# A change to a kernel

A Trainium2 kernel in raw Bass. Each change is traced through the code before it is run; then its result is given, and at the end why.

## The inputs

From the reference program:

~~~python
kernel_name = 'mk_conv_preact_d4_conv_nchw2048_r4_1588b6'
~~~

The reference program's inputs, by name, type and shape:

~~~text
x: float32 [4, 512, 16, 32]
L0_conv_gate_w: float32 [8, 512]
L0_conv_w1: float32 [8, 1024, 512]
L0_conv_w2: float32 [8, 512, 1024]
L0_conv_w3: float32 [8, 1024, 512]
L1_conv_w3: float32 [512, 1, 3]
L1_conv_w7: float32 [512, 1, 7]
L1_conv_w15: float32 [512, 1, 15]
L1_conv_w_mix: float32 [32, 96]
L2_conv_w3: float32 [512, 1, 3]
L2_conv_w7: float32 [512, 1, 7]
L2_conv_w15: float32 [512, 1, 15]
L2_conv_w_mix: float32 [32, 96]
L3_conv_w3: float32 [512, 1, 3]
L3_conv_w7: float32 [512, 1, 7]
L3_conv_w15: float32 [512, 1, 15]
L3_conv_w_mix: float32 [32, 96]
~~~

## The kernel

This version passes the check below. Parts that the changes do not touch are left out, as marked.

~~~python
import concourse.bass as bass
from concourse import mybir
from contextlib import ExitStack
from dataclasses import dataclass
P = 128
BATCH, SEQ, D, F, E = 4, 512, 512, 1024, 8
QUARTERS = SEQ // P
TILES = BATCH * QUARTERS
TOKENS = BATCH * SEQ
TOP_K = 2
KD = D // P
KF = F // P
HALF = KF // 2
# ... lines 14 to 16 left out
FIRST_BLOCKS = 3
MAX_BLOCKS = (TOP_K * TOKENS + E * (P - 1)) // P + FIRST_BLOCKS - 1
COLUMNS = MAX_BLOCKS + 1
GATE_AT, GATE_WIDTH = 24, 56
FOUND, FOUND_TIMES = 6, 21
# ... lines 22 to 27 left out
GROUPS = D // HD
# ... lines 29 to 31 left out
GROUP_SIZE = GROUP * D
# ... lines 33 to 92 left out
TILE_SLOT = {1: 0, 3: 0, 2: 1, 4: 2, 0: 2, 5: 3, 7: 4, 6: 4}
# ... lines 94 to 128 left out
def build(nc, x, gate_wT, w13T, w2T, taps, mixT, out):
    f32, f32r, i32, u32 = mybir.dt.float32, mybir.dt.float32r, mybir.dt.int32, mybir.dt.uint32
    ALU, ACT, AX = mybir.AluOpType, mybir.ActivationFunctionType, mybir.AxisListType
    acc = nc.dram_tensor("acc", [TOKENS + P, D], f32).ap()
    filters = nc.dram_tensor("filters", [QUARTERS, HD, ROW_OF_FILTERS], f32).ap()
    with ExitStack() as ctx:
        def sb(name, shape, dt=f32):
            return ctx.enter_context(nc.sbuf_tensor(name, shape, dt))
        def sem(name):
            return ctx.enter_context(nc.semaphore(name))
        ident = sb("ident", [P, P])
        group_mean = sb("group_mean", [P, P])
        whole = sb("whole", [P, P])
        y_row = sb("y_row", [P, D])
# ... lines 143 to 146 left out
        lasting = Lasting(ident, group_mean, whole, y_row, to_row, put, row_value, table, sem("filters_out"), sem("up_done"),
                          sem("down_done"), sem("w13_ok"), sem("w2_ok"), sem("added"), sem("sp_passed"), sem("pair_end_ok"))
# ... lines 149 to 152 left out
class Lasting:
    ident: object
# ... lines 155 to 164 left out
    w13_ok: object
# ... lines 166 to 169 left out
def last_block_of(eng, table, e, following=0):
    return eng.value_load(table[0:1, bass.ds(e, 1)], min_val=0, max_val=MAX_BLOCKS - 1 - following)
# ... lines 172 to 174 left out
def experts_part(nc, block, lasting_ctx, x, gate_wT, w13T, w2T, acc, taps, mixT, filters, lasting):
    f32, f32r, i32, u32 = mybir.dt.float32, mybir.dt.float32r, mybir.dt.int32, mybir.dt.uint32
    ALU, ACT, AX = mybir.AluOpType, mybir.ActivationFunctionType, mybir.AxisListType
    ident, group_mean, y_row, to_row, put, row_value, table = (
        lasting.ident, lasting.group_mean, lasting.y_row, lasting.to_row, lasting.put, lasting.row_value, lasting.table)
    filters_out, up_done, down_done, w13_ok, w2_ok, added, sp_passed = (
        lasting.filters_out, lasting.up_done, lasting.down_done, lasting.w13_ok, lasting.w2_ok, lasting.added, lasting.sp_passed)
    x_rows = x.rearrange("b (p q) h w -> b p q (h w)", q=QUARTERS)
    x_tokens = x.rearrange("b t h w -> (b t) (h w)")
    normal = nc.dram_tensor("normal", [TOKENS, D], f32).ap()
    normal_rows = normal.rearrange("(b p q) n -> b p q n", b=BATCH, q=QUARTERS)
    with ExitStack() as ctx:
        def sb(name, shape, dt=f32):
            return ctx.enter_context(nc.sbuf_tensor(name, shape, dt))
        def ps(name, shape):
            return ctx.enter_context(nc.psum_tensor(name, shape, f32))
        def sem(name):
            return lasting_ctx.enter_context(nc.semaphore(name))
        front = sb("front", [P, 2 * KD * 2 * F + KD * P], f32r)
        w13_hi, w13_lo = (front[:, n * KD * 2 * F:(n + 1) * KD * 2 * F].rearrange("p (k t n) -> p k t n", k=KD, t=2) for n in range(2))
        xT_hi = front[:, 2 * KD * 2 * F:].rearrange("p (k n) -> p k n", k=KD)
        rows = sb("rows", [P, TILES, D])
# ... lines 197 to 201 left out
        w13_raw = sb("w13_raw", [P, KD, 2, F])
        w2_raw = sb("w2_raw", [P, KF, D])
        with ExitStack() as early:
            late_xT = early.enter_context(nc.sbuf_tensor("late_xT", [P, 2, KD, SEQ], f32))
        w2_hi = sb("w2_hi", [P, KF, D], f32r)
        w2_lo = sb("w2_lo", [P, KF, D], f32r)
        with ExitStack() as early:
            tables = early.enter_context(nc.sbuf_tensor("tables", [P, 2 * KF * P], f32))
        hT_hi = sb("hT_hi", [P, KF, P], f32r)
        hT_lo = sb("hT_lo", [P, KF, P], f32r)
        xT_lo = sb("xT_lo", [P, KD, P], f32r)
        block_row = sb("block_row", [P, D])
# ... lines 214 to 217 left out
        gate_sb = sb("gate_sb", [P, KD, GATE_WIDTH])
        with ExitStack() as early:
            found = early.enter_context(nc.sbuf_tensor("found", [P, BATCH, QUARTERS, FOUND], f32r))
            row_stats = early.enter_context(nc.sbuf_tensor("row_stats", [P, FIRST_BLOCKS, 4], f32))
# ... lines 222 to 231 left out
        gate_xT = [early_w2.rearrange("p (s k n) -> p s k n", s=2, k=KD)[:, b] for b in range(2)] + [late_xT[:, b] for b in range(2)]
        first_place = w2_lo[:, :, :].rearrange("p k n -> p (k n)").rearrange("p (n i s) -> p n i s", n=2, s=P)
        at_block = [late_rows[:, j * TILES * COLUMNS:(j + 1) * TILES * COLUMNS].rearrange("p (i c) -> p i c", i=TILES) for j in range(TOP_K)]
        rest = TOP_K * TILES * COLUMNS
        slot_row, late_from_here = (late_rows[:, rest + n * P:rest + (n + 1) * P] for n in range(2))
# ... lines 237 to 242 stand in the diff
        row_id = sb("row_id", [P, COLUMNS])
        no_row = sb("no_row", [P, COLUMNS])
        bn = sb("bn", [P, BATCH, QUARTERS, 6])
        mv = sb("mv", [P, BATCH, 2])
        gmv = sb("gmv", [P, BATCH, 2])
        dev = sb("dev", [P, 2, BATCH])
        lane_stats = sb("lane_stats", [P, BATCH, 2])
        spread = sb("spread", [P, 3, BATCH])
        first_row = sb("first_row", [P, FIRST_BLOCKS], i32)
        ids = sb("ids", [P, TILES])
        pad_id = sb("pad_id", [P, 1])
# ... lines 254 to 259 stand in the diff
        from_here = silu[:, 0:P]
        gate_sum = silu[:, P:P + E]
        gate_total = silu[:, P + E:P + 2 * E]
        mean_gate = silu[:, 2 * P:2 * P + BATCH * E].rearrange("p (b e) -> p b e", e=E)
        nblocks = sb("nblocks", [P, 4, E])
# ... lines 265 to 272 left out
        xT_ps = ps("xT_ps", [P, 512])
        gate_ps = ps("gate_ps", [P, 2, 512])
        up_ps = ps("up_ps", [P, 2, 512])
        hT_ps = ps("hT_ps", [P, KF, P])
        y_ps = ps("y_ps", [P, 512])
# ... lines 278 to 298 left out
        logits = sem("logits")
        first_mask_ok = sem("first_mask_ok")
        first_ranks = sem("first_ranks")
        first_place_ok = sem("first_place_ok")
        first_found = sem("first_found")
# ... lines 304 to 309 stand in the diff
        table_ready = sem("table_ready")
        found_block_ok = sem("found_block_ok")
        routed = sem("routed")
        values_done = sem("values_done")
        route_ok = sem("route_ok")
        fetch_ok = sem("fetch_ok")
        put_ok = sem("put_ok")
        normal_out = sem("normal_out")
        w13_in = [sem(f"w13_in{k}") for k in range(KD)]
        w2_in = [sem(f"w2_in{k}") for k in range(2)]
        w13_hi_ok = sem("w13_hi_ok")
        w2_hi_ok = sem("w2_hi_ok")
        row_in = sem("row_in")
        xT_done = sem("xT_done")
        xT_hi_ok = sem("xT_hi_ok")
        xT_ok = sem("xT_ok")
        silu_ok = sem("silu_ok")
        hidden_ok = sem("hidden_ok")
        hT_done = sem("hT_done")
        hT_hi_ok = sem("hT_hi_ok")
        hT_ok = sem("hT_ok")
# ... lines 331 to 340 left out
        def first_bank(n):
            return y_ps if n == 2 else hT_ps[:, n * HALF:(n + 1) * HALF, :].rearrange("p k n -> p (k n)")
        def by_group(q):
            return filters[q, :, q * HD:q * HD + CHUNKS * P // HD * 2 * LAGS].rearrange("r (a n) -> r a n", n=2 * LAGS)
        def load_w13(eng, e, k):
            eng.dma_start(w13_raw[:, k], w13T[bass.ds(e, 1), k].rearrange("o p t n -> (o p) t n"))\
               .then_inc(w13_in[k], 16)
        def load_w2(eng, e, half):
            k = slice(half * KF // 2, (half + 1) * KF // 2)
            eng.dma_start(w2_raw[:, k], w2T[bass.ds(e, 1), :, k].rearrange("o p t n -> (o p) t n"))\
               .then_inc(w2_in[half], 16)
        def later_blocks(eng, new_expert, body, after_first):
            eng.wait_ge(table_ready, 1)
            last = last_block_of(eng, table, 0)
            with eng.If(last > FIRST_BLOCKS - 1):
                with eng.Fori(FIRST_BLOCKS, last + 1) as g:
# ... lines 357 to 366 left out
        @block.sync
        def _(sp):
            for b in range(BATCH):
                sp.dma_start(rows[:, b * QUARTERS:(b + 1) * QUARTERS, 0:D], x_rows[b]).then_inc(x_in[b], 16)
            for k in range(KD):
# ... lines 372 to 379 stand in the diff
            sp.wait_ge(normal_out, 16 * BATCH)
# ... lines 381 to 386 stand in the diff
                    if k >= 2:
                        sp.wait_ge(w13_in[k - 2], 16 * (e + 1))
                    load_w13(sp, e, k)
                for half in range(2):
                    sp.wait_ge(w2_ok, (e - 1) * 2 + half + 1)
                    sp.wait_ge(w13_in[KD - 2 + half], 16 * (e + 1))
                    load_w2(sp, e, half)
                for i in range(2):
                    wait_apart(sp, filter_ok, e * 2 + (i - 1), sp_passed)
                    for q in range(QUARTERS):
                        sp.dma_start(by_group(q)[:, bass.ds(e * 8 + (4 * i - 8), P // HD)],
                                     filter_sb[:, i].rearrange("p s n -> p (s n)")).then_inc(filters_out, 16)
        @block.gpsimd
        def _(pool):
            steps = [0]
            def step(ins):
                steps[0] += 1
                ins.then_inc(pool_step, 1)
                pool.wait_ge(pool_step, steps[0])
            step(nc.gpsimd.memset(ident[:, :], 0.0))
            step(nc.gpsimd.affine_select(out=ident[:, :], in_=ident[:, :], compare_op=ALU.not_equal, fill=1.0,
# ... lines 408 to 430 left out
                                allow_small_or_imprecise_dtypes=True))
            step(nc.gpsimd.iota(rev[:, :], pattern=[[-1, E]], base=E, channel_multiplier=0,
                                allow_small_or_imprecise_dtypes=True))
            step(nc.gpsimd.iota(thresholds[:, :], pattern=[[P, TILES]], base=0, channel_multiplier=0,
                                allow_small_or_imprecise_dtypes=True))
# ... lines 436 to 444 stand in the diff
                nc.gpsimd.tensor_copy(fetch[:, :], from_row[:, at]).then_inc(fetch_ok, 1)
                wait_apart(pool, fetch_ok, g - (FIRST_BLOCKS - 1), passed)
                gather(fetch[:, 0:1], normal)
            def add_block(g):
                pool.wait_ge(acc_ready, 16)
                wait_apart(pool, added, 16 * (g + 1), y_free)
                nc.gpsimd.tensor_copy(put[:, :], to_row[:, bass.ds(g + 1, 1)]).then_inc(put_ok, 1)
                wait_apart(pool, put_ok, g + 1, passed)
                wait_apart(pool, y_ok, g + 1 + FREE, passed)
                pool.indirect_dma_start(
                    out=acc[:, :], out_offset=bass.IndirectOffsetOnAxis(put[:, 0:1].bitcast(u32), 0),
                    in_=y_row[:, :], in_offset=None, compute_op=ALU.add).then_inc(added, 16)
# ... lines 457 to 472 stand in the diff
                           x.rearrange("b (p a) h w -> (b p) (a h w)", a=TOKENS // P)).then_inc(acc_ready, 16)
            pool.wait_ge(route_ok, 1)
            pool.wait_ge(xT_done, FIRST_BLOCKS)
            fetch_rows(FIRST_BLOCKS)
            pool.wait_ge(values_ok, 1)
            add_block(0)
            def body(e, g, first):
                pool.wait_ge(xT_done, g + 1)
                fetch_rows(g + 1)
                add_block(g - 2)
            later_blocks(pool, lambda e, g: None, body, lambda e, g: None)
            g = last_block_of(pool, table, E - 1)
            add_block(g - 1)
            add_block(g)
            pool.wait_ge(added, 16 * (g + 2))
            pool.wait_ge(row_in, 16 * (g + 2))
        @block.scalar
        def _(act):
            act.sem_inc(y_ok, FREE)
            act.dma_start(gate_sb[:, :, :], gate_wT).then_inc(gate_in, 16)
            def copy_gate_xT(b):
                for k in range(KD):
                    act.wait_ge(gxT_ps, KD * b + k + 1)
                    nc.scalar.activation(gate_xT[b][:, k, :], gate_banks[k], ACT.Copy).then_inc(gxT_sb, 1)
            act.wait_ge(pool_step, 2)
            nc.scalar.activation(spread[:, 1, 0:1], ident[:, 0:1], ACT.Sqrt)
# ... lines 499 to 501 left out
            nc.scalar.activation(logits_T[:, :], xT_ps[:, :], ACT.Copy).then_inc(logits_T_ok, 1)
            act.wait_ge(rooted, 1)
            nc.scalar.activation(spread[:, 1, :], spread[:, 0, :], ACT.Sqrt).then_inc(rooted, 1)
            def split_w13(e, g0, chunks=range(KD)):
                for k in chunks:
                    act.wait_ge(w13_in[k], 16 * (e + 1))
# ... lines 508 to 517 stand in the diff
            def after_first(e, g0):
                split_w2(e, g0)
                if not isinstance(e, int):
                    for i in range(2):
                        act.wait_ge(product_ok, e * 2 + (i - 1))
                        nc.scalar.activation(filter_sb[:, i, 0].bitcast(f32r), filter_sb[:, i, 1], ACT.Copy).then_inc(filter_hi_ok, 1)
            def xT_high(g):
                act.wait_ge(xT_done, g + 1)
                nc.scalar.activation(xT_hi[:, :, :].rearrange("p a n -> p (a n)"), xT_ps[:, :], ACT.Copy).then_inc(xT_hi_ok, 1)
# ... lines 527 to 530 left out
            def weigh_y(g):
                act.wait_ge(down_done, g + 1 + FREE)
                act.wait_ge(y_free, g + 1)
                nc.scalar.activation(y_row[:, :], y_ps[:, :], ACT.Copy,
                                     scale=row_value[:, bass.ds(g + 1, 1)]).then_inc(y_ok, 1)
            def silu_of(g):
                act.wait_ge(up_done, KD * (g + 1))
                if not isinstance(g, int) or g:
                    act.wait_ge(hidden_ok, g)
                nc.scalar.activation(silu[:, :].rearrange("p (a n) -> p a n", a=2), gate_ps[:, :, :], ACT.Silu).then_inc(silu_ok, 1)
            def normalise(b):
                act.wait_ge(scales_ok, 1)
                r = rows[:, b * QUARTERS:(b + 1) * QUARTERS, 0:D]
# ... lines 544 to 549 left out
            def load_silu():
                nc.scalar.activation(spread[:, 0, 0:1], spread[:, 0, 0:1], ACT.Silu)
            split_w13(0, 0)
            for b in range(PAIR):
                normalise(b)
# ... lines 555 to 564 stand in the diff
            nc.scalar.activation(best[:, 3, :], best[:, 2, :], ACT.Exp).then_inc(exped, 1)
            load_silu()
            silu_of(1)
            xT_high(2)
            act.wait_ge(down_done, 1 + FREE)
            act.wait_ge(added, 16)
            nc.scalar.activation(y_row[:, :], y_ps[:, :], ACT.Copy).then_inc(y_taken, 1)
# ... lines 572 to 587 left out
        def _(dve):
            steps = [0]
            def step(ins):
                steps[0] += 1
                ins.then_inc(d_step, 1)
                dve.wait_ge(d_step, steps[0])
# ... lines 594 to 598 left out
            def lane_sums(b):
                dve.wait_ge(x_in[b], 16)
                for q in range(QUARTERS):
                    count(nc.vector.bn_stats(bn[:, b, q, :], rows[:, b * QUARTERS + q, 0:D]))
# ... lines 603 to 606 left out
            nc.vector.tensor_reduce(pick_expert[:, :], ident[:, :].rearrange("p (k e) -> p e k", k=KD), axis=AX.X, op=ALU.add).then_inc(pick_expert_ok, 1)
# ... lines 608 to 619 left out
            step(nc.vector.tensor_tensor(dev[:, 0, :], mv[:, :, 0], gmv[:, :, 0], ALU.subtract))
# ... lines 621 to 629 left out
            step(nc.vector.tensor_tensor(lg[:, :, :].rearrange("p (b q) e -> p b q e", q=QUARTERS),
                                         y_ps[:, 0:TILES * E].rearrange("p (q b e) -> p b q e", b=BATCH, e=E),
                                         mean_gate[:, :, None, :].to_broadcast([P, BATCH, QUARTERS, E]), ALU.subtract))
# ... lines 633 to 639 left out
            count(nc.vector.tensor_tensor(found[:, :, :, 3:5], lane_stats[:, :, None, :].to_broadcast(per_row), found[:, :, :, 1:3].bitcast(f32), ALU.subtract))
# ... lines 641 to 646 left out
            step(nc.vector.tensor_tensor(first_slot, first_running, hT_ps[:, 0, 0:TILES], ALU.subtract))
# ... lines 648 to 654 left out
                                        first_slot[:, t, None].to_broadcast(wide), ALU.is_equal).then_inc(first_place_ok, len(quarters))
            def take_first(n):
                bank = first_bank(n)
                dve.wait_ge(first_found, n + 1)
                nc.vector.tensor_scalar(first_row[:, n:n + 1], bank[:, 0:1], -1.0, 0.0, ALU.add, ALU.max).then_inc(first_row_ok, 1)
                step(nc.vector.tensor_copy(row_stats[:, n, 0:2], bank[:, 1:3]))
                count(nc.vector.tensor_tensor(row_stats[:, n, 2:4], row_stats[:, n, 0:2], bank[:, 3:5], ALU.add))
# ... lines 662 to 668 stand in the diff
                return nc.vector.tensor_tensor(w13_lo[:, k, t], w13_raw[:, k, t], w13_hi[:, k, t].bitcast(f32), ALU.subtract)
            def xT_low(g):
                dve.wait_ge(xT_hi_ok, g + 1)
                nc.vector.tensor_tensor(xT_lo[:, :, :].rearrange("p a n -> p (a n)"), xT_ps[:, :],
                                        xT_hi[:, :, :].rearrange("p a n -> p (a n)").bitcast(f32), ALU.subtract).then_inc(xT_ok, 1)
            def hT_low(g):
                dve.wait_ge(hT_hi_ok, g + 1)
                nc.vector.tensor_tensor(hT_lo[:, :, :], hT_ps[:, :, :], hT_hi[:, :, :].bitcast(f32),
                                        ALU.subtract).then_inc(hT_ok, 1)
            def hide(g):
                dve.wait_ge(silu_ok, g + 1)
                if not isinstance(g, int) or g:
                    dve.wait_ge(hT_done, g)
                nc.vector.tensor_tensor(hidden[:, :].rearrange("p (a n) -> p a n", a=2),
                                        silu[:, :].rearrange("p (a n) -> p a n", a=2), up_ps[:, :, :],
                                        ALU.mult).then_inc(hidden_ok, 1)
            def split_w2(e, g0):
                for half in range(2):
                    dve.wait_ge(w2_hi_ok, 2 * e + (half + 1))
                    k = slice(half * KF // 2, (half + 1) * KF // 2)
                    nc.vector.tensor_tensor(w2_lo[:, k], w2_raw[:, k], w2_hi[:, k].bitcast(f32),
                                            ALU.subtract).then_inc(w2_ok, 1)
            first_places(0, range(0, 2))
            first_places(0, range(2, 4))
            first_places(1, range(0, 1))
            take_first(0)
# ... lines 695 to 712 stand in the diff
                step(nc.vector.tensor_tensor(eq[:, :, :], source[:, :, :], best[:, which, :, None].to_broadcast(bc), ALU.is_equal))
                step(nc.vector.tensor_tensor(score[:, :, :], eq[:, :, :], rev[:, None, :].to_broadcast(bc), ALU.mult))
# ... lines 715 to 720 stand in the diff
            step(nc.vector.tensor_tensor(best[:, 2, :], best[:, 1, :], best[:, 0, :], ALU.subtract))
            nc.vector.tensor_tensor(best[:, 2, :].rearrange("p (b q) -> p b q", q=QUARTERS), best[:, 2, :].rearrange("p (b q) -> p b q", q=QUARTERS),
                                    lane_stats[:, :, 1:2].to_broadcast([P, BATCH, QUARTERS]), ALU.mult).then_inc(gap_ready, 1)
            hT_low(0)
            split_w2(0, 0)
            normalise_rows(2)
            dve.wait_ge(consts, 4)
            def weigh_picks():
                dve.wait_ge(exped, 1)
                step(nc.vector.tensor_scalar(best[:, 4, :], best[:, 3, :], 1.0, None, ALU.add))
                step(nc.vector.reciprocal(best[:, 5, :], best[:, 4, :]))
                step(nc.vector.tensor_tensor(pick_weight[:, 1, :], best[:, 3, :], best[:, 5, :], ALU.mult))
                step(nc.vector.tensor_copy(pick_weight[:, 0, :], best[:, 5, :]))
                step(nc.vector.tensor_copy(weight_part[:, 0], pick_weight[:, :, :]))
# ... lines 735 to 740 stand in the diff
            step(nc.vector.tensor_tensor(over[:, :, :], running[:, :, TILES - 1:TILES].to_broadcast([P, E, TILES]),
                                         thresholds[:, None, :].to_broadcast([P, E, TILES]), ALU.is_gt))
            step(nc.vector.tensor_reduce(nblocks[:, 0, :], over[:, :, :], axis=AX.X, op=ALU.add))
            step(nc.vector.tensor_scalar(nblocks[:, 0, 0:1], nblocks[:, 0, 0:1], float(FIRST_BLOCKS), None, ALU.max))
            step(nc.vector.tensor_tensor_scan(nblocks[:, 1, :], restart[:, 0, 1:1 + E], nblocks[:, 0, :], 0.0, ALU.mult, ALU.add))
            step(nc.vector.tensor_tensor(nblocks[:, 2, :], nblocks[:, 1, :], nblocks[:, 0, :], ALU.subtract))
            for b in range(PAIR):
                end = (b + 1) * QUARTERS
# ... lines 749 to 756 stand in the diff
            step(nc.vector.tensor_scalar(slot_id[:, :, :], slot_id[:, :, :], P - 1, None, ALU.bitwise_and))
            step(nc.vector.tensor_copy(slot_low[:, :, :], slot_id[:, :, :]))
            step(nc.vector.tensor_tensor(slot_base[:, :, :], best[:, 6:8, :], slot_low[:, :, :], ALU.subtract))
            nc.vector.tensor_scalar(table[0:1, 0:E], nblocks[0:1, 1, :], 1.0, None, ALU.subtract).then_inc(table_ready, 1)
            hide(1)
            xT_low(2)
# ... lines 763 to 777 left out
            def take_ids():
                dve.wait_ge(values_done, 1)
                step(nc.vector.tensor_copy(row_id[:, :], xT_ps[:, 0:COLUMNS]))
                step(nc.vector.tensor_scalar(from_row[:, :], row_id[:, :], -1.0, 0.0, ALU.add, ALU.max))
                dve.sem_inc(route_ok, 1)
            def take_targets():
                step(nc.vector.tensor_scalar(no_row[:, :], row_id[:, :], 0.0, None, ALU.is_equal))
                step(nc.vector.tensor_scalar(no_row[:, :], no_row[:, :], pad_id[:, :], None, ALU.mult))
                count(nc.vector.scalar_tensor_tensor(to_row[:, 1:1 + COLUMNS], row_id[:, :], -1.0, no_row[:, :], ALU.add, ALU.add))
# ... lines 787 to 790 left out
            def take_weights():
                step(nc.vector.tensor_copy(row_value[:, 1:1 + COLUMNS], xT_ps[:, COLUMNS:2 * COLUMNS]))
                nc.vector.tensor_tensor(row_value[:, 1:1 + COLUMNS], row_value[:, 1:1 + COLUMNS],
                                        xT_ps[:, 2 * COLUMNS:3 * COLUMNS], ALU.add).then_inc(values_ok, 1)
            def split_w13(e, g0, chunks=range(KD)):
                for k in chunks:
                    dve.wait_ge(w13_hi_ok, KD * e + (k + 1))
                    nc.vector.tensor_tensor(w13_lo[:, k], w13_raw[:, k], w13_hi[:, k].bitcast(f32),
                                            ALU.subtract).then_inc(w13_ok, 1)
            def after_first(e, g0):
                dve.wait_ge(filters_out, e * 128 + (FILTERS_FREE - 128))
                for i in range(2):
                    c = bass.ds(e * 2 + (i - 2), 1)
# ... lines 804 to 812 left out
                split_w2(e, g0)
                for i in range(2):
                    dve.wait_ge(filter_hi_ok, e * 2 + (i - 1))
                    nc.vector.tensor_tensor(filter_sb[:, i, 1].bitcast(f32r), filter_sb[:, i, 1], filter_sb[:, i, 0],
                                            ALU.subtract).then_inc(filter_ok, 1)
            def body(e, g, first):
                hT_low(g - 1)
                hide(g)
                xT_low(g + 1)
# ... lines 822 to 825 left out
            expand_weights(0)
            find_block(1)
            find_place(1)
            flush()
            expand_weights(1)
# ... lines 831 to 840 stand in the diff
            dve.wait_ge(filter_zero, 2)
            later_blocks(dve, split_w13, body, after_first)
            hT_low(last_block_of(dve, table, E - 1))
        @block.tensor
        def _(pe):
# ... lines 846 to 848 left out
            def keep_clock(n):
                for _ in range(n):
                    nc.tensor.matmul(gate_ps[:, 0, 0:256], ident[:, :], rows[:, TILES - 1, 0:256], start=True, stop=True)
            def transpose_batch(b):
                pe.wait_ge(x_in[b], 16)
                for k in range(KD):
                    if b:
                        pe.wait_ge(gxT_sb, KD * (b - 1) + k + 1)
                    for q in range(QUARTERS):
                        last = nc.tensor.transpose(gate_banks[k][:, q * P:(q + 1) * P],
                                                   rows[:, b * QUARTERS + q, k * P:(k + 1) * P], ident[:, :])
                    last.then_inc(gxT_ps, 1)
            def gate_product(b):
                at = GATE_AT - b * E
                for k in range(KD):
                    pe.wait_ge(gxT_sb, KD * b + k + 1)
                    last = nc.tensor.matmul(xT_ps[k * HD:(k + 1) * HD, :], gate_sb[:, k, at:at + HD], gate_xT[b][:, k, :],
                                            start=(b == 0), stop=(b == BATCH - 1))
                last.then_inc(gate_done, 1)
            for _ in range(9):
                nc.tensor.matmul(gate_ps[:, 0, 0:P], ident[:, :], ident[:, :], start=True, stop=True)
# ... lines 870 to 887 left out
            for q in range(QUARTERS):
                last = nc.tensor.matmul(y_ps[:, q * HD:(q + 1) * HD], logits_T[:, q * P:(q + 1) * P], pick_expert[:, :], start=True, stop=True)
# ... lines 890 to 895 left out
            def find_first(n, quarters=range(QUARTERS)):
                pe.wait_ge(first_place_ok, QUARTERS * n + quarters.stop)
                into = first_bank(n)[:, 0:FOUND * FOUND_TIMES].rearrange("p (t v) -> p t v", v=FOUND)
                for i in range(quarters.start * QUARTERS, quarters.stop * QUARTERS):
                    last = nc.tensor.matmul(into, first_place[:, n % 2, i, :], found[:, i // QUARTERS, i % QUARTERS, None, :].to_broadcast([P, FOUND_TIMES, FOUND]),
# ... lines 901 to 910 left out
            def find(j):
                pe.wait_ge(found_block_ok, j + 1)
                for i in range(TILES):
                    last = nc.tensor.matmul(xT_ps[:, 0:FINDINGS * COLUMNS], place[:, j, i, :], found_block[:, j, i].rearrange("p v c -> p (v c)"),
                                            start=(j == 0 and i == 0), stop=(j == TOP_K - 1 and i == TILES - 1))
                return last
            def next_rows(g):
                if isinstance(g, int) and g < FIRST_BLOCKS:
# ... lines 919 to 926 stand in the diff
                    pe.wait_ge(y_ok, g + FREE)
                pe.wait_ge(w2_ok, w2_count)
                pe.wait_ge(hT_hi_ok, g + 1)
                for k in range(KF):
                    for b in (w2_hi, w2_lo):
                        nc.tensor.matmul(y_ps[:, :], hT_hi[:, k, :], b[:, k, :], start=(k == 0 and b is w2_hi), stop=False)
                pe.wait_ge(hT_ok, g + 1)
                for k in range(KF):
                    last = nc.tensor.matmul(y_ps[:, :], hT_lo[:, k, :], w2_hi[:, k, :], start=False, stop=(k == KF - 1))
                last.then_inc(down_done, 1)
            def up_group(k, a, b):
                for t, o in ((0, gate_ps), (1, up_ps)):
                    for n in range(2):
                        last = nc.tensor.matmul(o[:, n, :], a[:, k, :], b[:, k, t, n * 512:(n + 1) * 512],
                                                start=(k == 0 and a is xT_hi and b is w13_hi),
                                                stop=(k == KD - 1 and a is xT_lo))
                return last
            def up_chunk(k):
                for a, b in ((xT_hi, w13_hi), (xT_hi, w13_lo), (xT_lo, w13_hi)):
                    last = up_group(k, a, b)
                last.then_inc(up_done, 1)
            def first_up_chunk(k):
                pe.wait_ge(w13_hi_ok, k + 1)
                up_group(k, xT_hi, w13_hi)
                pe.wait_ge(w13_ok, k + 1)
# ... lines 952 to 954 left out
            def turn_hidden(g):
                pe.wait_ge(hidden_ok, g + 1)
                for k in range(KF):
                    last = nc.tensor.transpose(hT_ps[:, k, :], hidden[:, k * P:(k + 1) * P], ident[:, :])
                last.then_inc(hT_done, 1)
            def body(e, g, first):
                pe.wait_ge(xT_ok, g + 1)
                for k in range(KD):
                    pe.wait_ge(w13_ok, KD * e + (k + 1))
                    up_chunk(k)
# ... lines 965 to 969 left out
            for k in range(KD):
                first_up_chunk(k)
            next_rows(1)
            find_first(2)
            turn_hidden(0)
# ... lines 975 to 988 stand in the diff
            up_chunk(0)
            up_chunk(1)
            up_chunk(2)
            find(0)
            up_chunk(3)
# ... lines 994 to 1001 left out
def conv_part(nc, block, lasting_ctx, acc, out, filters, lasting):
    f32, f32r = mybir.dt.float32, mybir.dt.float32r
    ALU, ACT, AX = mybir.AluOpType, mybir.ActivationFunctionType, mybir.AxisListType
    ident, group_mean, whole, filters_out, table = lasting.ident, lasting.group_mean, lasting.whole, lasting.filters_out, lasting.table
# ... lines 1006 to 1010 left out
    with ExitStack() as ctx:
        def sb(name, shape, dt=f32):
            return ctx.enter_context(nc.sbuf_tensor(name, shape, dt))
        def ps(name, shape):
            return ctx.enter_context(nc.psum_tensor(name, shape, f32))
        def sem(name):
            return lasting_ctx.enter_context(nc.semaphore(name))
        split = sb("split", [P, GROUPS, 2, PAIR, LEAD + P, PAIR], f32r)
        stream = sb("stream", [P, GROUPS, COLS])
        rowed = sb("rowed", [P, BATCH, QUARTERS, D])
# ... lines 1021 to 1096 left out
        def _(sp):
            def load_rows(b):
                sp.dma_start(rowed[:, b], acc_rows[b]).then_inc(rows_in[b], 16)
            def load_filters(i):
                l, h = HEAD_SEQUENCE[i]
                if RING_AFTER[i] is not None:
                    sp.wait_ge(head_done, RING_AFTER[i])
                for s, j0, n, taken, count in head_runs(h):
                    at, width = (RING_PLACE[h] + taken) * 2 * P, count * P
                    sp.dma_start(ring[:, at:at + 2 * n * width].bitcast(f32).rearrange("p (a n) -> p a n", n=width),
                                 filter_rows[:, 2 * (l * GROUPS + j0):2 * (l * GROUPS + j0 + n), SCALE_AT[s]:SCALE_AT[s] + width]).then_inc(ring_in[h], 16)
                at = (RING_PLACE[h] + head_windows(h) - 2) * 2 * P
                for half, m in zip((1, 0), head_shared(h)):
                    s, j, count = head_parts(h)[m]
                    begin = SCALE_AT[s] + count * P
                    sp.dma_start(ring[half * P // 2:(half + 1) * P // 2, at:at + 2 * P].bitcast(f32).rearrange("p (a n) -> p a n", n=P),
# ... lines 1113 to 1116 left out
                sp.dma_start(ring[:, at + P:at + 2 * P].bitcast(f32), filter_rows[:, 2 * (l * GROUPS + j) + 1, begin:begin + P]).then_inc(ring_in[h], 16)
                for half in range(2):
                    sp.dma_start(ring[half * P // 2:(half + 1) * P // 2, at:at + P].bitcast(f32),
                                 filter_rows[P // 2:P, 2 * (l * GROUPS + j), begin:begin + P]).then_inc(ring_in[h], 16)
            sp.wait_ge(filters_out, FILTERS_FREE + 16 * QUARTERS * CHUNKS)
            sp.wait_ge(lasting.w2_ok, 2 * E)
            load_filters(0)
            sp.wait_ge(lasting.w13_ok, KD * E)
            sp.wait_ge(lasting.pair_end_ok, 1)
            for b in range(PAIR):
                wait_apart(sp, lasting.added, sp.value_load(table[0:1, E + b:E + b + 1], min_val=16, max_val=16 * (MAX_BLOCKS + 1)), lasting.sp_passed)
                load_rows(b)
            last = last_block_of(sp, table, E - 1)
            wait_apart(sp, lasting.down_done, last + 1 + FREE, lasting.sp_passed)
            sp.wait_ge(rows_in[PAIR - 1], 16)
            load_filters(1)
            wait_apart(sp, lasting.added, 16 * (last + 2), lasting.sp_passed)
# ... lines 1134 to 1138 left out
            for tasks, first, end, bs in STORES:
                sp.wait_ge(placed, tasks)
                for b in bs:
                    sp.dma_start(out_rows[b, :, :, first * HD:end * HD], rowed[:, b, :, first * HD:end * HD]).then_inc(stored, 16)
                    stores += 1
            sp.wait_ge(stored, 16 * stores)
        @block.gpsimd
        def _(pool):
# ... lines 1147 to 1150 left out
            def share(l, i):
                tile, pair = SHARES[i]
                slot = TILE_SLOT[tile]
# ... lines 1154 to 1158 left out
                for half, j in ((1, 2 * tile), (0, 2 * tile + 1)):
                    nc.gpsimd.tensor_copy(both_parts(shared[half * P // 2:(half + 1) * P // 2, slot], pair),
# ... lines 1161 to 1250 left out
        def _(dve):
# ... lines 1252 to 1257 left out
            def lane_centre(b):
# ... lines 1259 to 1262 left out
                nc.vector.tensor_tensor(lane_dev[:, n:n + 1], lane[:, n, 0:1], lane_group[:, b, 0:1], ALU.subtract).then_inc(lane_step, 1)
# ... lines 1264 to 1267 left out
                nc.vector.tensor_scalar(stream[:, :, b * P:(b + 1) * P].rearrange("p j (q d) -> p j q d", d=HD),
                                        rowed[:, b].rearrange("p q (j d) -> p j q d", d=HD),
                                        lane_group[:, b, 0:1], None, ALU.subtract).then_inc(first_ok, 1)
# ... lines 1271 to 1288 left out
            def norm(l, i):
# ... lines 1290 to 1295 left out
                nc.vector.tensor_tensor(t, x, over_spans(mean, pair), ALU.subtract).then_inc(centred, 1)
                dve.wait_ge(centred, n - len(PIECES) + 1)
                nc.vector.tensor_tensor(t, t, over_spans(rstd, pair), ALU.mult).then_inc(normed, 1)
            def low(l, i):
# ... lines 1300 to 1304 left out
                nc.vector.tensor_tensor(split_of(j, 1, pair), by_batch(scaled[n % SCALED][:, columns(pair)], pair),
                                        split_of(j, 0, pair).bitcast(f32), ALU.subtract).then_inc(low_ok, 1)
# ... lines 1307 to 1313 left out
            def reduce(r, last_task, heads, pair):
                if r >= 2:
                    dve.wait_ge(totalled, r - 1)
                into = partial[r % 2]
                dve.wait_ge(summed, last_task + 1)
                nc.vector.tensor_reduce(into[:, 0, spans(pair)],
# ... lines 1320 to 1323 left out
                nc.vector.tensor_reduce(into[:, 1, spans(pair)],
                                        squares[:, first:first + len(heads), columns(pair)].rearrange("p n (g f) -> p g n f", f=SPAN),
                                        axis=AX.XY, op=ALU.add).then_inc(reduced, 1)
            def stats_begin(l, pair):
# ... lines 1328 to 1334 left out
                nc.vector.tensor_tensor(var[:, g], stat_ps[:, 0, 1, g], msq[:, g], ALU.subtract).then_inc(stat_step, 1)
# ... lines 1336 to 1419 left out
        def _(pe):
# ... lines 1421 to 1427 left out
            def spread_lanes(pair):
                pe.wait_ge(lane_step, LANE_STEPS * (pair + 1))
                for b in batches(pair):
                    at = slice(b * P // SPAN, (b + 1) * P // SPAN)
                    ins = nc.tensor.matmul(stat_ps[:, 0, 1, at], lane_rstd[:, b:b + 1].to_broadcast([P, P]), ident[:, 0:P:SPAN], start=True, stop=True)
                ins.then_inc(spread, 1)
            def turn(i):
# ... lines 1435 to 1438 left out
                for b in batches(pair):
                    last = nc.tensor.transpose(turn_ps[i % 2][:, b * P:(b + 1) * P], stream[:, j, b * P:(b + 1) * P], ident[:, :])
                last.then_inc(turned, 1)
            def unturn(n):
# ... lines 1443 to 1447 left out
                for b in batches(pair):
                    last = nc.tensor.transpose(turn_ps[k % 2][:, b * P:(b + 1) * P], stream[:, h, b * P:(b + 1) * P], ident[:, :])
# ... lines 1450 to 1546 left out
def kernel(**inputs):
# ... lines 1548 to 1552 left out
    w13T = np.stack([w.transpose(0, 2, 1).reshape(E, KD, P, F) for w in (w1, w3)], axis=3)
    w2T = w2.transpose(0, 2, 1).reshape(E, KF, P, D).transpose(0, 2, 1, 3)
    gate_wT = np.zeros((P, KD, GATE_WIDTH), np.float32)
    gate_wT[:, :, GATE_AT:GATE_AT + E] = a["L0_conv_gate_w"].T.reshape(KD, P, E).transpose(1, 0, 2)
# ... lines 1557 to 1574 left out
~~~

## The check

Each version is built for the chip and then run in the instruction-level simulator with its race detector on. The run must end, and the outputs must be finite and agree with the reference within bounds. A version can fail by a data race, a semaphore race, a deadlock, NaN or inf, wrong values, a read of memory that it has not written, or a refusal by the build. The simulator fills memory that was never written with NaN and refuses most reads of bytes that still belong to an earlier tile. The race detector takes semaphore waits and drains, with what follows from them, as order. Queue order serves between TensorE's matmuls and transposes, except in the row-tile case below; on another engine it does not order a compute instruction's write after an earlier compute instruction's read, whatever the distance. It also counts as data races, when nothing orders them, two engines on one PSUM bank and 32-partition quadrant, reads included; two matmuls from different row tiles of one tiling mode into one bank and quadrant; and two Pool instructions in which different Q7 cores both read or both write the same 16 partitions, the cores being counted from each operand's start partition. A wait on an engine's compute instruction covers its earlier compute instructions. Most reads of SBUF or PSUM bytes last written under another tensor's name are refused, padding included.

## Change 1, to the kernel above

~~~diff
--- before.py
+++ after.py
@@ -237,6 +237,7 @@
         restart = late_rows[:, rest + 2 * P:rest + 3 * P].rearrange("p (e i) -> p e i", i=TILES)
         first_slot_row = tables[:, 0:FIRST_BLOCKS * P].rearrange("p (n s) -> p n s", n=FIRST_BLOCKS)
         rest = FIRST_BLOCKS * P
+        ahead_row = tables[:, KF * P:KF * P + D]
         above, first_mask, first_running, first_slot, first_restart = (tables[:, rest + n * TILES:rest + (n + 1) * TILES] for n in range(5))
         weight_part = sb("weight_part", [P, PARTS_OF_WEIGHT, TOP_K, TILES], f32r)
         pad_row = y_row[:, :]
@@ -254,6 +255,7 @@
         rev = sb("rev", [P, E])
         thresholds = sb("thresholds", [P, TILES])
         eq, score, pick1, pick2, lg2, mask, slot = (scratch[:, n, :].rearrange("p (i e) -> p i e", e=E) for n in range(7))
+        ahead = lg2
         both_picks, both_slots = (scratch[:, n:n + 2, :].rearrange("p j (i e) -> p j i e", e=E) for n in (2, 0))
         over, totals, running = (scratch[:, n, :].rearrange("p (e i) -> p e i", i=TILES) for n in range(7, 10))
         above_first = hidden[:, 0:TILES * E].rearrange("p (i e) -> p i e", e=E)
@@ -304,6 +306,7 @@
         first_row_ok = sem("first_row_ok")
         row_normed = sem("row_normed")
         ranks = sem("ranks")
+        ranks_taken = sem("ranks_taken")
         mask_ready = sem("mask_ready")
         gap_ready = sem("gap_ready")
         exped = sem("exped")
@@ -372,8 +375,9 @@
                 load_w13(sp, 0, k)
             sp.wait_ge(gate_done, BATCH)
             sp.wait_ge(row_in, 16)
-            for half in range(2):
-                load_w2(sp, 0, half)
+            load_w2(sp, 0, 0)
+            sp.wait_ge(row_in, 32)
+            load_w2(sp, 0, 1)
             for b in range(BATCH):
                 sp.wait_ge(normed, b + 1)
                 sp.dma_start(normal_rows[b], rows[:, b * QUARTERS:(b + 1) * QUARTERS, 0:D]).then_inc(normal_out, 16)
@@ -381,6 +385,7 @@
             sp.dma_start(taps_sb, taps).then_inc(taps_in, 16)
             sp.dma_start(mix_sb, mixT).then_inc(taps_in, 16)
             sp.wait_ge(values_done, 1)
+            sp.wait_ge(row_in, 16 * (FIRST_BLOCKS + 1))
             with sp.Fori(1, E) as e:
                 for k in range(KD):
                     sp.wait_ge(w13_ok, (e - 1) * KD + k + 1)
@@ -436,9 +441,9 @@
             step(nc.gpsimd.memset(thresholds[:, 0:1], -1.0))
             nc.gpsimd.iota(first_slot_row, pattern=[[P, FIRST_BLOCKS], [1, P]], base=1, channel_multiplier=0,
                            allow_small_or_imprecise_dtypes=True).then_inc(consts, 1)
-            def gather(row, source):
+            def gather(row, source, into=block_row):
                 pool.indirect_dma_start(
-                    out=block_row[:, :], out_offset=None, in_=source,
+                    out=into[:, :], out_offset=None, in_=source,
                     in_offset=bass.IndirectOffsetOnAxis(row.bitcast(u32), 0)).then_inc(row_in, 16)
             def fetch_rows(g):
                 at = slice(g, g + 1) if isinstance(g, int) else bass.ds(g, 1)
@@ -457,16 +462,15 @@
             pool.wait_ge(first_row_ok, 1)
             gather(first_row[:, 0:1], x_tokens)
             pool.wait_ge(first_row_ok, 2)
+            gather(first_row[:, 1:2], x_tokens, ahead_row)
+            pool.wait_ge(first_row_ok, 3)
             pool.wait_ge(xT_done, 1)
-            gather(first_row[:, 1:2], x_tokens)
+            gather(first_row[:, 2:3], x_tokens)
             pool.wait_ge(normal_out, 16 * BATCH)
             step(nc.gpsimd.iota(slot_row, pattern=[[1, P]], base=0, channel_multiplier=0, allow_small_or_imprecise_dtypes=True))
             step(nc.gpsimd.memset(restart[:, :, :], 1.0))
             step(nc.gpsimd.memset(restart[:, :, 0:1], 0.0))
             fill_from_here(late_from_here).then_inc(consts, 1)
-            pool.wait_ge(first_row_ok, 3)
-            pool.wait_ge(xT_done, 2)
-            gather(first_row[:, 2:3], x_tokens)
             pool.wait_ge(row_in, 16 * FIRST_BLOCKS)
             pool.dma_start(acc[TOKENS:TOKENS + P, :], pad_row).then_inc(added, 16)
             pool.dma_start(acc[0:TOKENS, :].rearrange("(p a) n -> p (a n)", p=P),
@@ -508,10 +512,10 @@
                     if not isinstance(e, int):
                         act.wait_ge(up_done, g0 * KD + (k + 1 - KD))
                     nc.scalar.activation(w13_hi[:, k], w13_raw[:, k], ACT.Copy).then_inc(w13_hi_ok, 1)
-            def split_w2(e, g0):
+            def split_w2(e, g0, halves=range(2)):
                 if not isinstance(e, int):
                     act.wait_ge(down_done, g0 + FREE)
-                for half in range(2):
+                for half in halves:
                     act.wait_ge(w2_in[half], 16 * (e + 1))
                     k = slice(half * KF // 2, (half + 1) * KF // 2)
                     nc.scalar.activation(w2_hi[:, k], w2_raw[:, k], ACT.Copy).then_inc(w2_hi_ok, 1)
@@ -555,10 +559,11 @@
             xT_high(0)
             for b in range(PAIR, BATCH):
                 normalise(b)
-            split_w2(0, 0)
+            split_w2(0, 0, range(1))
             load_silu()
             silu_of(0)
             xT_high(1)
+            split_w2(0, 0, range(1, 2))
             act.wait_ge(first_place_ok, 4 * FIRST_BLOCKS)
             hT_high(0)
             act.wait_ge(gap_ready, 1)
@@ -662,7 +667,8 @@
             def normalise_rows(n):
                 dve.wait_ge(row_in, 16 * (n + 1))
                 flush()
-                nc.vector.tensor_scalar(block_row[:, :], block_row[:, :], row_stats[:, n, 2:3], row_stats[:, n, 3:4],
+                row = ahead_row if n == 1 else block_row[:, :]
+                nc.vector.tensor_scalar(row, row, row_stats[:, n, 2:3], row_stats[:, n, 3:4],
                                         ALU.subtract, ALU.mult).then_inc(row_normed, 1)
             def first_low(k, t=slice(0, 2)):
                 dve.wait_ge(w13_hi_ok, k + 1)
@@ -695,18 +701,14 @@
             for quarter in range(1, 4):
                 first_places(1, range(quarter, quarter + 1))
             count(first_low(0, slice(0, 1)))
+            take_first(1)
             normalise_rows(0)
             first_low(0, slice(1, 2)).then_inc(w13_ok, 1)
             xT_low(0)
-            first_low(1).then_inc(w13_ok, 1)
-            take_first(1)
-            first_low(2).then_inc(w13_ok, 1)
-            first_low(3).then_inc(w13_ok, 1)
+            for k in range(1, KD):
+                first_low(k).then_inc(w13_ok, 1)
             normalise_rows(1)
             first_places(2, range(0, 4))
-            hide(0)
-            xT_low(1)
-            take_first(2)
             bc = [P, TILES, E]
             def top(source, which, best_of, onehot):
                 step(nc.vector.tensor_reduce(best[:, which, :], source[:, :, :], axis=AX.X, op=ALU.max))
@@ -715,6 +717,9 @@
                 step(nc.vector.tensor_reduce(best[:, best_of, :], score[:, :, :], axis=AX.X, op=ALU.max))
                 step(nc.vector.tensor_tensor(onehot[:, :, :], score[:, :, :], best[:, best_of, :, None].to_broadcast(bc), ALU.is_equal))
             top(lg, 0, 6, pick1)
+            hide(0)
+            xT_low(1)
+            take_first(2)
             step(nc.vector.scalar_tensor_tensor(lg2[:, :, :], pick1[:, :, :], LOW, lg[:, :, :], ALU.mult, ALU.add))
             top(lg2, 1, 7, pick2)
             nc.vector.tensor_tensor(mask[:, :, :], pick1[:, :, :], pick2[:, :, :], ALU.add).then_inc(mask_ready, 1)
@@ -735,6 +740,7 @@
                 count(nc.vector.tensor_tensor(weight_part[:, 1], pick_weight[:, :, :], weight_part[:, 0].bitcast(f32), ALU.subtract))
             dve.wait_ge(ranks, 2)
             step(nc.vector.tensor_scalar(totals[:, :, :], y_ps[:, P:2 * P].rearrange("p (i e) -> p e i", e=E), float(GROUP_SIZE), None, ALU.mult))
+            nc.vector.tensor_copy(ahead, y_ps[:, 0:P].rearrange("p (i e) -> p i e", e=E)).then_inc(ranks_taken, 1)
             step(nc.vector.tensor_tensor_scan(running[:, :, :].rearrange("p e i -> p (e i)"),
                                               restart[:, :, :].rearrange("p e i -> p (e i)"),
                                               totals[:, :, :].rearrange("p e i -> p (e i)"), 0.0, ALU.mult, ALU.add))
@@ -749,8 +755,8 @@
                 count(nc.vector.tensor_scalar(pair_over[0:1, b, :], thresholds[0:1, :], running[0:1, E - 1, end - 1:end], None, ALU.is_lt))
             step(nc.vector.tensor_scalar(nblocks[:, 3, :], nblocks[:, 2, :], float(P), None, ALU.mult))
             step(nc.vector.tensor_tensor(running[:, :, :], running[:, :, :], nblocks[:, 3, :, None].to_broadcast([P, E, TILES]), ALU.add))
-            step(nc.vector.tensor_tensor(slot[:, :, :], running[:, :, :].rearrange("p e i -> p i e"),
-                                         y_ps[:, 0:P].rearrange("p (i e) -> p i e", e=E), ALU.subtract))
+            dve.wait_ge(ranks_taken, 1)
+            step(nc.vector.tensor_tensor(slot[:, :, :], running[:, :, :].rearrange("p e i -> p i e"), ahead, ALU.subtract))
             step(nc.vector.tensor_tensor(both_slots, slot[:, None, :, :].to_broadcast([P, TOP_K, TILES, E]), both_picks, ALU.mult))
             step(nc.vector.tensor_reduce(best[:, 6:8, :], both_slots, axis=AX.X, op=ALU.add))
             step(nc.vector.tensor_copy(slot_id[:, :, :], best[:, 6:8, :]))
@@ -831,10 +837,10 @@
             dve.wait_ge(found_block_ok, TOP_K)
             dve.sem_inc(routed, 1)
             hT_low(1)
+            take_ids()
+            take_weights()
+            take_targets()
             hide(2)
-            take_ids()
-            take_targets()
-            take_weights()
             take_pair_end()
             xT_low(3)
             dve.wait_ge(taps_in, 32)
@@ -919,8 +925,9 @@
                     pe.wait_ge(row_normed, g + 1)
                 else:
                     pe.wait_ge(row_in, 16 * (g + 1))
+                row = ahead_row if isinstance(g, int) and g == 1 else block_row[:, :]
                 for k in range(KD):
-                    last = nc.tensor.transpose(xT_ps[:, k * P:(k + 1) * P], block_row[:, k * P:(k + 1) * P], ident[:, :])
+                    last = nc.tensor.transpose(xT_ps[:, k * P:(k + 1) * P], row[:, k * P:(k + 1) * P], ident[:, :])
                 last.then_inc(xT_done, 1)
             def down(g, w2_count, taken=False):
                 if not taken:
@@ -975,14 +982,14 @@
             pe.wait_ge(xT_ok, 2)
             up_chunk(0)
             up_chunk(1)
+            up_chunk(2)
             pe.wait_ge(mask_ready, 1)
             pe.wait_ge(consts, 4)
             nc.tensor.matmul(y_ps[:, 0:P], late_from_here, mask[:, :, :].rearrange("p i e -> p (i e)"), start=True, stop=True).then_inc(ranks, 1)
             nc.tensor.matmul(y_ps[:, P:2 * P], whole, mask[:, :, :].rearrange("p i e -> p (i e)"), start=True, stop=True).then_inc(ranks, 1)
-            up_chunk(2)
             up_chunk(3)
             next_rows(2)
-            pe.wait_ge(table_ready, 1)
+            pe.wait_ge(ranks_taken, 1)
             down(0, 2)
             turn_hidden(1)
             pe.wait_ge(xT_ok, 3)
~~~

### Trace

1. Hunks in order.
 - `ahead_row = tables[:, 1024:1536]`, a new view.
 - `ahead = lg2`, which is scratch plane 4.
 - New semaphore `ranks_taken`.
 - SP: `load_w2` halves split by `row_in` 32; a wait for `row_in` 64 before the expert loop.
 - Pool: `gather` takes `into`; gather 1 goes to `ahead_row` without the `xT_done` 1 wait; gather 2 waits `first_row_ok` 3 and `xT_done` 1, and moves ahead of `normal_out`.
 - Act: `split_w2(0, 0)` in two parts.
 - DVE: `normalise_rows(1)` on `ahead_row`; `take_first(1)` earlier; `hide(0)`, `xT_low(1)`, `take_first(2)` after the first `top`; ranks copied to `ahead`; `take_weights` before `take_targets`, both before `hide(2)`.
 - PE: `next_rows(1)` reads `ahead_row`; rank products after `up_chunk(2)`; `down(0)` waits `ranks_taken`, not `table_ready`.

2. `ahead_row` bytes. `tables` has 2*8*128 = 2048 floats, released before `hT_hi` (1024) and `hT_lo` (1024), so the view overlays the first half of `hT_lo`. Printed tables stop at 384 + 80 = 464. Does `hT_low(0)` overwrite it too soon? It waits `hT_hi_ok` 1. On Act, `xT_high(1)` waits `xT_done` 2 before `hT_high(0)`, and `xT_done` 2 follows the transposes of `ahead_row`. That orders the write. The name is also consistent: gather, DVE and PE all use `tables`. Other uses of those columns in lines 222 to 231 are left out.

3. `ahead`. Last readers of `lg2` are stepped inside `top(lg2, 1, 7, pick2)`. The copy's source is `y_ps[:, 0:128]` as [P,16,8] fp32, one PSUM input to SBUF, legal on DVE. Planes written before its use are 7, 8, 9; `both_slots` (0, 1) comes after. `dve.wait_ge(ranks_taken, 1)` precedes the subtraction. Clean.

4. `y_ps` reuse. PE waits `ranks_taken` 1 and then writes in `down(0, 2)`. DVE reads of the bank are `totals`, stepped, and the copy itself; the slot subtraction now reads SBUF. `take_first(2)` is still before `mask_ready`, which gates the rank products. Dropping `table_ready` exposes no other printed read, and `later_blocks` waits it itself.

5. Progress. Does `take_first(1)` ahead of `normalise_rows(0)` wait for a PE instruction behind `next_rows(0)`? It needs `first_found` 2. The `find_first(1)` calls stand in omitted lines; a place before `next_rows` is possible (lines 901 to 910), and no cycle can be shown. `take_first(2)` needs `find_first(2)`, which follows `next_rows(1)` and needs `row_normed` 2 and `first_place_ok` 12; DVE gives both first. `hide(0)` needs `silu_ok` 1 from Act, which now first needs only `w2_in[0]`. `w2_in[1]` needs `row_in` 32, i.e. gather 1 after `first_row_ok` 2. No wait there returns to `silu_of(0)`.

6. SP waits. The fourth gather is `fetch_rows(3)`, unconditional after `route_ok` and `xT_done` 3, giving `row_in` 64 = 16*(3+1). The wait is reachable.

7. Shared `row_in`. Before, gather 1 waited `xT_done` 1, which follows `row_normed` 1 and so gather 0's landing. Now DVE raises `first_row_ok` to 2 in `take_first(1)` before it waits `row_in` 16 in `normalise_rows(0)`. Gathers 0 and 1 can both be in flight on one semaphore. The Trainium skill's DMA page states that engines finish independently, that two in-flight DMAs sharing a semaphore can fill an earlier wait's count, and that the same queue gives no completion order. So `row_in` 16 may be met partly by gather 1 while `block_row` is incomplete. The same holds for `row_in` 32 with gathers 1 and 2. Whether the detector splits one DMA's increments, or takes one Pool queue's DMAs as ordered, is not shown.

8. Block 2's buffer. Gather 2 writes `block_row` after `xT_done` 1, the last read of block 0's rows; block 1 lives in `ahead_row`. `normalise_rows(2)` waits 48, the total of three. Closed for this buffer.

9. `take_weights` before `take_targets`. `xT_ps` is read by `take_ids` and `take_weights`; `take_targets` reads `row_id`, stepped. Who reads its output `to_row`? Pool: `pool.wait_ge(values_ok, 1)`, `add_block(0)`, then `nc.gpsimd.tensor_copy(put[:, :], to_row[:, bass.ds(g + 1, 1)])`, column 1. The writer is DVE's `scalar_tensor_tensor(to_row[:, 1:1 + COLUMNS], ...)`.

10. Which wait orders them? `values_ok` is raised by the last instruction of `take_weights`. In the old order `take_targets` stood before it on DVE, so the wait covered the write. Now the increment comes before `take_targets` issues: two steps on `no_row`, then the write. A wait covers only earlier instructions.

11. Other waits before the copy: `route_ok` 1 is from `take_ids`, earlier still. `xT_done` 3 is from PE's `next_rows(2)`. Gather 3 reads `from_row`, ready at `route_ok`. `acc_ready` 16 and `added` 16 come from Pool's own DMAs of `x` and `pad_row`. The helper argument `y_free` is what Act waits on in `weigh_y`, so it reads as Pool's signal outward. The wait for `y_ok` stands after the copy and is too late. `hide(2)` now follows `take_targets`, but no wait on it precedes the copy.

12. So the read of `to_row[:, 1]` and its write are unordered. On a fast Pool the copy reads before the target ids exist. With happens-before detection the pair is a race whatever the timing.

13. Remaining: split of Act's `split_w2` keeps `w2_hi_ok` at 1 then 2, matched by DVE's 2*0 + half + 1. Moving the rank products only delays them.

14. Weighing. The certain fault in printed lines is `to_row`, written by DVE after the `values_ok` increment that guards Pool's read. The shared `row_in` is earlier in time, but its reporting depends on how DMA increments are modelled; it could show as a semaphore race or as a race on `block_row`. The forecast is a data race.

Verdict before the run: it fails with a data race (chance of passing: 5 in 100).

### Result

The version failed with a semaphore race.

~~~text
SemaphoreRace: Pool (I-242) increments semaphore 158:row_in from 16 to 32 and is not ordered after SP (I-61)'s wait for it >= 16, which can be met by Pool (I-238) (incremented it to 16) and also by this update: on hardware the wait may pass after either.
~~~

## Trying a fix

Step 7 found it: I-238 is likely gather 0, I-242 gather 1, and I-61 SP's `sp.wait_ge(row_in, 16)`. Gather 1 must follow gather 0's landing, so Pool waits for it. The patch also restores the order that steps 9 to 12 found broken for `to_row`.

~~~diff
--- before.py
+++ after.py
@@ -463,4 +463,5 @@
             gather(first_row[:, 0:1], x_tokens)
             pool.wait_ge(first_row_ok, 2)
+            pool.wait_ge(row_in, 16)
             gather(first_row[:, 1:2], x_tokens, ahead_row)
             pool.wait_ge(first_row_ok, 3)
@@ -839,6 +840,6 @@
             hT_low(1)
             take_ids()
+            take_targets()
             take_weights()
-            take_targets()
             hide(2)
             take_pair_end()
~~~

Pool's wait puts the increment to 32 after the one that SP and DVE count. Gather 2 already follows DVE's wait for 32 through `first_row_ok` 3, and `values_ok` again covers `to_row`. The new wait needs only gather 0, so it adds no cycle. Left-out lines remain a risk: other uses of `tables`, and PE's order around `values_done`, now awaited before `hide(2)`. A pass is the likelier outcome. Chance of passing: 77 in 100.

The patched version passed the check.

The run confirms that the patched version passes the check; it was not run on a chip. Pool's `pool.wait_ge(row_in, 16)` cures the fault and gives up the overlap of gathers 0 and 1, while `ahead_row` and the dropped `xT_done` 1 wait stay. The `to_row` reorder follows from the printed order, but no run tested it alone, and it returns that pair of lines to the old order.

## Why change 1 failed

An increment that a wait does not count is safe when ordered after that wait, or after the increments it counts. SP's wait never held gather 1 back; before the change the second way protected it, through DVE's `row_normed`. The Trainium skill's DMA page shows why a chip could be harmed: engines finish independently, so `normalise_rows(0)` could read stale partitions of `block_row` (not run).

The trace in hindsight. Step 7 found the mechanism but left open how the detector treats DMA increments. That did not need settling: the check lists semaphore races and takes semaphore waits and drains as order, no wait put gather 1 after gather 0's landing, and the skill page denies completion order within a queue and names the case of two DMAs on one semaphore. Step 7 also tested only DVE's waits, not those of SP.

Its claim that "the same holds for `row_in` 32 with gathers 1 and 2" is false. Gather 2 waits `first_row_ok` 3, from `take_first(2)`, which DVE issues after `normalise_rows(1)` has waited for 32. It therefore comes after the increments that SP's wait for 32 counts as well.

Step 14 ranked `to_row` first as "the certain fault" and so forecast a data race, although it noted that the `row_in` pair comes earlier. Steps 9 to 12 hold on the printed order, but no run reported that fault: the patched version mends it together with the first.

To carry over. When a change lets a DMA or another instruction that increments a semaphore issue earlier, or drops a wait before it, look at every wait, on any engine, for a lower count of that semaphore. Where that wait could be met by the increment in place of one that it counts, the increment must be ordered after that wait, or after the increments that the wait counts. If neither holds there, it is a semaphore race.
